# A change to a kernel

A Trainium2 kernel in raw Bass. Each change is traced through the code before it is run; then its result is given, and at the end why.

## The inputs

From the reference program:

~~~python
kernel_name = 'mk_gnn_preln_d4_gnn_r8_56a604'
~~~

The reference program's inputs, by name, type and shape:

~~~text
x: float32 [384, 512]
src: int32 [12672]
dst: int32 [12672]
edge_attr_128: float32 [12672, 128]
edge_type_2: int32 [12672]
L0_gnn_Wq: float32 [512, 512]
L0_gnn_Wk: float32 [512, 512]
L0_gnn_Wv: float32 [512, 512]
L0_gnn_bq: float32 [512]
L0_gnn_bk: float32 [512]
L0_gnn_bv: float32 [512]
L1_gnn_basis1: float32 [30, 512, 512]
L1_gnn_att1: float32 [2, 30]
L1_gnn_gate_w1: float32 [2, 512, 1]
L1_gnn_root1: float32 [512, 512]
L1_gnn_bias1: float32 [512]
L1_gnn_basis2: float32 [30, 512, 512]
L1_gnn_att2: float32 [2, 30]
L1_gnn_gate_w2: float32 [2, 512, 1]
L1_gnn_root2: float32 [512, 512]
L1_gnn_bias2: float32 [512]
L2_gnn_W1: float32 [512, 1024]
L2_gnn_att_src1: float32 [8, 128]
L2_gnn_att_dst1: float32 [8, 128]
L2_gnn_b1: float32 [1024]
L2_gnn_W2: float32 [1024, 512]
L2_gnn_att_src2: float32 [8, 64]
L2_gnn_att_dst2: float32 [8, 64]
L2_gnn_b2: float32 [512]
L3_gnn_W1: float32 [512, 640]
L3_gnn_b1: float32 [512]
L3_gnn_W2: float32 [512, 512]
L3_gnn_b2: float32 [512]
L3_gnn_W_ih: float32 [1536, 512]
L3_gnn_W_hh: float32 [1536, 512]
L3_gnn_b_ih: float32 [1536]
L3_gnn_b_hh: float32 [1536]
L3_gnn_gamma: float32 [512]
L3_gnn_beta: float32 [512]
L3_gnn_run_mean: float32 [512]
L3_gnn_run_var: float32 [512]
~~~

## The kernel

This version passes the check below. Parts that the changes do not touch are left out, as marked.

~~~python
from contextlib import ExitStack
import concourse.bass as bass
import concourse.mybir as mybir
from concourse.alu_op_type import AluOpType as ALU
ACT = mybir.ActivationFunctionType
AX_X = mybir.AxisListType.X
F32 = mybir.dt.float32
F32R = mybir.dt.float32r
BF16 = mybir.dt.bfloat16
F16 = mybir.dt.float16
I32 = mybir.dt.int32
P = 128
N = 384
NT = N // P
F = 512
FC = F // P
E = 12672
ET = E // P
ED = 128
HEADS = 8
D0 = F // HEADS
BASES = 30
REL = 2
LN_EPS = 1e-5
BN_EPS = 1e-5
SLOPE = 0.2
FAR = -1e30
C1, C2 = 128, 64
ROWS = 4
KP = BASES * ROWS
HALF = F // 2
SLOT = 2048
PM = SLOT // F
PB = HALF // ROWS // PM
TB = PB // 4
PS, DS = 3, 4
DB = BASES // 2
EB = 3
SR, VR = 6, 8
NB = 6
BW = N // NB
SLACK = 400
KEY = 1024
LB = 9
WIN = 96
STEP = 32
PAD = 16
LAG = 3
LC = 3
def blocks_of(t):
    per = E // NB
    return [m for m in range(NB) if P * t - SLACK < per * (m + 1) and P * (t + 1) + SLACK > per * m]
VISITS = [(t, m) for t in range(ET) for m in blocks_of(t)]
FIRST = [min(v for v, (t, b) in enumerate(VISITS) if b == m) for m in range(NB)]
LAST = [max(v for v, (t, b) in enumerate(VISITS) if b == m) for m in range(NB)]
PLAIN = [sum(1 for u in range(v + 1) if u not in LAST) for v in range(len(VISITS))]
UPTO = [max(v for v, (u, b) in enumerate(VISITS) if u == t) + 1 for t in range(ET)]
def build(nc, a, out):
    with ExitStack() as ctx:
        def sb(name, shape, dt=F32):
            return ctx.enter_context(nc.sbuf_tensor(name, shape, dt))
        def sem(name):
            return ctx.enter_context(nc.semaphore(name))
        ps = ctx.enter_context(nc.psum_tensor("ps", [P, 8, 512], F32))
        mixm = sb("mixm", [P, 26624])
        ring_d = mixm[:, 0:DS * SLOT].rearrange("p (k n) -> p k n", k=DS)
        ring_p = mixm[:, DS * SLOT:(DS + PS) * SLOT].rearrange("p (k n) -> p k n", k=PS)
        w_mix = [mixm[:, o:o + 4096] for o in (14336, 22528)]
        def w_rows(l, r, c):
            return w_mix[l][:, (r * FC + c) * F:(r * FC + c + 1) * F]
        node = sb("node", [P, 10752])
        roots = node[:, 0:4096].rearrange("p (l c n) -> p l c n", l=2, c=FC)
        wvm = node[:, 4096:5888].rearrange("p (c n) -> p c n", c=FC)
        wqkv = node[:, 5888:6656].rearrange("p (c n) -> p c n", c=FC)
        attT = node[:, 6656:7808].rearrange("p (t n) -> p t n", t=NT)
        qT = node[0:D0, 7808:8192]
# ... lines 77 to 97 left out
        mixc = sb("mixc", [P, 2, BASES, REL])
        spread = sb("spread", [P, 2, 192])
        gw = sb("gw", [P, 2, FC, REL])
        bqk = sb("bqk", [D0, 2])
        stats = sb("stats", [P, NT, 6])
        mv = sb("mv", [P, NT, 2])
# ... lines 104 to 113 left out
        gate = sb("gate", [P, NT, REL])
        ga_w = [mixm[:, 18432:22528].rearrange("p (c n) -> p c n", c=FC),
                mixm[:, 0:4096].rearrange("p (c n) -> p c n", c=2 * FC)]
        ga_wT = [mixm[:, 14336:18432].rearrange("p (j n) -> p j n", j=HEADS),
                 mixm[:, 4096:8192].rearrange("p (j n) -> p j n", j=FC)]
        ga_b = mixm[:, 8192:9728]
        C = [C1, C2]
# ... lines 121 to 163 left out
        with nc.sbuf_tensor("early", [P, 1472], F32) as early:
# ... lines 165 to 172 left out
        with nc.sbuf_tensor("mats", [P, 4, NT, N], F32) as mats:
# ... lines 174 to 179 left out
        nodes_dram = nc.dram_tensor("nodes_scratch", (N, F), F32, kind="Internal").ap()
        ld_x, ld_edge, ld_l0, ld_mixc, ld_l1 = (sem(f"ld_{n}") for n in ("x", "edge", "l0", "mixc", "l1"))
        ld_wvm, ld_row0 = sem("ld_wvm"), sem("ld_row0")
        ld_sp = sem("ld_sp")
        ld_p = [sem(f"ld_p{k}") for k in range(PS)]
        ld_d = [sem(f"ld_d{k}") for k in range(DS)]
        out_sem = sem("out_sem")
# ... lines 187 to 229 left out
        p_used = sem("p_used")
        w_cp = sem("w_cp")
        sp_ok = sem("sp_ok")
        x2_ok = sem("x2_ok")
        ld_ga = [sem("ld_ga0"), sem("ld_ga1")]
        ld_gaT = [sem("ld_gaT0"), sem("ld_gaT1")]
        ld_gaa = sem("ld_gaa")
# ... lines 237 to 294 left out
        gn_v = sem("gn_v")
        gn_s = sem("gn_s")
        out_ok = sem("out_ok")
        bank = [ps[:, b, :] for b in range(8)]
        def bank3(b, w):
            return bank[b][:, 0:NT * w].rearrange("p (t n) -> p t n", t=NT)
        def cols(t):
            return slice(t * P, (t + 1) * P)
        YB = [5, 0, 4, 5, 0, 4, 5, 0]
        OB = [1, 2, 3]
        def hx_banks(g):
            return ([0, 1, 2], 1) if g else ([0, 1, 2, 3, 6, 7], 2)
        mean = node[:, 5888:5888 + F - D0]
        grz = tmp[:, 0:4, :].rearrange("p (b a) n -> p b (a n)", b=2)
        gn = tmp[:, 4:6, :]
        gd = tmp[:, 6:8, :]
        GB = [1, 2, 3, 1, 2, 3, 1, 2, 3]
        block = ctx.enter_context(nc.Block())
        @block.sync
        def _(sp):
            sp.dma_start(edge_i[:], a["edge"]).then_inc(ld_edge, 16)
            sp.dma_start(x[:], a["x"]).then_inc(ld_x, 16)
            sp.dma_start(wqkv, a["wqkv"]).then_inc(ld_l0, 16)
            sp.dma_start(bqk[:], a["bqk"]).then_inc(ld_l0, 16)
            sp.dma_start(spread[0:KP], a["spread"]).then_inc(ld_sp, 16)
            def load_p(b):
                if b >= PS:
                    sp.wait_ge(p_used, b - PS + 1)
                sp.dma_start(ring_p[0:KP, b % PS, :], a["basis_p"][b]).then_inc(ld_p[b % PS], 16)
            load_p(0)
            sp.dma_start(wvm, a["wvm"]).then_inc(ld_wvm, 16)
            for b in range(1, PS):
                load_p(b)
            sp.dma_start(ga_a[0][:], a["ga_a1"]).then_inc(ld_gaa, 16)
            sp.wait_ge(set_ok, 1)
            for e in range(2):
                sp.dma_start(ga_a[1][e * C2:(e + 1) * C2, e], a["ga_a2"][:, e]).then_inc(ld_gaa, 16)
            sp.dma_start(gw[:], a["gw"]).then_inc(ld_l1, 16)
            sp.dma_start(rows[:, 1:3], a["rows"][1:3].partition_broadcast(P)).then_inc(ld_l1, 16)
            for b in range(PS, 8):
                load_p(b)
            sp.dma_start(roots, a["roots"]).then_inc(ld_l1, 16)
            for b in range(8, 24):
                load_p(b)
            sp.dma_start(ga_w[0], a["ga_w1"]).then_inc(ld_ga[0], 16)
            sp.wait_ge(rg_mm, NT)
            sp.dma_start(ga_wT[0], a["ga_w1T"]).then_inc(ld_gaT[0], 16)
            for b in range(24, 2 * PB):
                load_p(b)
            sp.dma_start(w1b[:], a["w1b"]).then_inc(ld_l3, 16)
            sp.dma_start(bn[:], a["bn"]).then_inc(ld_l3, 16)
            sp.wait_ge(p_used, 2 * PB)
            sp.dma_start(ga_b, a["ga_b"].partition_broadcast(P)).then_inc(ld_gab, 16)
            sp.dma_start(b1, a["b1"].partition_broadcast(P)).then_inc(ld_l3, 16)
            sp.wait_ge(mix_done, 4 * BASES)
            sp.dma_start(ga_wT[1], a["ga_w2T"]).then_inc(ld_gaT[1], 16)
            sp.dma_start(ga_w[1], a["ga_w2"]).then_inc(ld_ga[1], 16)
            sp.wait_ge(rg_mm, 2 * NT)
            sp.dma_start(w1a, a["w1a"]).then_inc(ld_l3, 16)
            sp.wait_ge(x2_ok, NT)
            sp.dma_start(b_hh, a["b_hh"].partition_broadcast(P)).then_inc(ld_l3, 16)
            sp.wait_ge(hx_mm, 2 * NT)
            sp.dma_start(w_hh, a["w_hh"]).then_inc(ld_l3, 16)
            sp.dma_start(w_ih, a["w_ih"]).then_inc(ld_ih, 16)
            sp.dma_start(w2, a["w2"]).then_inc(ld_ih, 16)
            sp.wait_ge(pv_used, 2 * HEADS)
            sp.dma_start(b_ih, a["b_ih"].partition_broadcast(P)).then_inc(ld_b3, 16)
            sp.wait_ge(ls_sum, 1)
            def edges(i, first):
                for m in range(LB // LC):
                    if not first:
                        sp.wait_ge(sum_ok, i * LB + (LC * m - LB + LC))
                    at = bass.ds(i * (LB // LC) + m, 1)
                    sp.dma_start(ea[:, m:m + 1, :], a["edge_attr"][:, at, :]).then_inc(ld_ea[m], 16)
                    sp.dma_start(idx[:, m:m + 1, :], a["src_idx"][:, at, :]).then_inc(ld_ea[m], 16)
# ... lines 370 to 379 left out
        def _(pool):
            nc.gpsimd.iota(iota32[:], [[1, N]], base=0, channel_multiplier=0,
                           allow_small_or_imprecise_dtypes=True)
            nc.gpsimd.iota(keys, [[KEY, 2], [1, N]], base=0, channel_multiplier=0,
                           allow_small_or_imprecise_dtypes=True)
            for f, end in ((lo_f, 0), (hi_f, 1)):
                t = 0
                while t < ET:
                    edge = min(blocks_of(t)) if end == 0 else max(blocks_of(t)) + 1
                    u = t
                    while u < ET and edge == (min(blocks_of(u)) if end == 0 else max(blocks_of(u)) + 1):
                        u += 1
                    nc.gpsimd.memset(f[:, t:u], float(BW * edge))
                    t = u
            nc.gpsimd.iota(start_f[:], [[STEP, ET // LB], [0, LB]], base=-PAD, channel_multiplier=0,
                           allow_small_or_imprecise_dtypes=True)
            nc.gpsimd.iota(pidx[:], [[0, 1]], base=0, channel_multiplier=1,
                           allow_small_or_imprecise_dtypes=True).then_inc(consts, 1)
            def load_d(k):
                if k >= DS:
                    pool.wait_ge(mix_done, 4 * (k - DS) + 4)
                pool.dma_start(ring_d[:, k % DS, :], a["basis_d"][k]).then_inc(ld_d[k % DS], 16)
            pool.wait_ge(ld_x, 16)
            pool.dma_start(rows[:, 0], a["rows"][0].partition_broadcast(P)).then_inc(ld_row0, 16)
            pool.dma_start(mixc[:], a["mixc"].partition_broadcast(P)).then_inc(ld_mixc, 16)
            pool.wait_ge(ld_l0, 32)
            for k in range(2 * DB):
                load_d(k)
            for n in range(2 * HEADS):
                pool.wait_ge(exg_ok, n + 1)
                hd = n % HEADS
                nc.gpsimd.tensor_tensor(ex[:, hd % 3], ex[:, hd % 3], cnt, ALU.mult).then_inc(pg_ok, 1)
            nc.gpsimd.memset(pool_mark[:], 0.0).then_inc(marks, 1)
            pool.wait_ge(pn_st, 16)
            def mark(n):
                pool.wait_ge(marks, n)
                nc.gpsimd.tensor_tensor(pool_mark[:], pool_mark[:], pool_mark[:], ALU.add).then_inc(marks, 1)
            def gathers(i, first):
                n = 1 if first else i * (LB + LB // LC) + (1 - LB)
                for q in range(LB):
                    if q % LC == 0:
                        pool.wait_ge(ld_ea[q // LC], i * 32 + 32)
                        mark(n)
                        n = n + 1
                    if not first:
                        pool.wait_ge(lo_ok, i * LB + (q - LB + 1))
                        mark(n)
                        n = n + 1
                    nc.gpsimd.indirect_dma_start(
                        out=got[:, q, :], out_offset=None, in_=nodes_dram,
                        in_offset=bass.IndirectOffsetOnAxis(ap=idx[:, q // LC, q % LC:q % LC + 1], axis=0)
                    ).then_inc(ld_got[q], 16)
            gathers(0, True)
            with pool.Fori(1, ET // LB) as i:
                gathers(i, False)
        @block.scalar
        def _(act):
            def ln_act(s, before=None):
                act.wait_ge(ln_var, s + 1)
                nc.scalar.activation(lnv[:], ve[:], ACT.Ln).then_inc(s_step, 1)
                act.wait_ge(s_step, (s if before is None else before) + 1)
                nc.scalar.activation(y0[:], lnv[:], ACT.Exp, scale=-0.5).then_inc(ln_y, 1)
                act.wait_ge(ln_scale, s + 1)
                for t in range(NT):
                    nc.scalar.activation(h[:, t, :], x[:, t, :], ACT.Relu, bias=nbias[:, t:t + 1],
                                         scale=rstd[:, t:t + 1]).then_inc(h_ok, 1)
            def hT_act(s):
                for c in (1, 3):
                    act.wait_ge(hT_mm, FC * s + c + 1)
                    nc.scalar.copy(hT[:, c, :], bank[c][:, 0:N]).then_inc(hT_s, 1)
            def rows_out(n):
                act.wait_ge(p_used, TB * (n + 1))
                l, q = divmod(n, HALF // 64)
                for r in range(REL):
                    to = w_rows(l, r, q // 2)[64 * (q % 2):64 * (q % 2) + 64, :]
                    nc.scalar.copy(to, bank[6 + n % 2][64 * r:64 * r + 64, :]).then_inc(w_cp, 1)
            def relational_act(l):
                act.wait_ge(gate_mm, l + 1)
                nc.scalar.activation(gate[:], bank3(4, REL), ACT.Sigmoid).then_inc(gate_ok, 1)
                for g in range(REL * FC):
                    act.wait_ge(yT_mm, REL * FC * l + g + 1)
                    nc.scalar.copy(yT[:, g, :], bank[YB[g]][:, 0:N]).then_inc(yT_ok, 1)
            ln_act(0)
            hT_act(0)
            act.wait_ge(ld_l0, 32)
            for n, (t_, b) in enumerate(((qT, 0), (kT, 1))):
                act.wait_ge(l0_mm, n + 1)
                nc.scalar.activation(t_, bank[b][0:D0, 0:N], ACT.Identity,
                                     bias=bqk[:, n:n + 1]).then_inc(qk_ok, 1)
            act.wait_ge(l0_mm, 4)
            nc.scalar.activation(mean, bank[3][:, 0:F - D0], ACT.Identity, scale=1.0 / N).then_inc(mean_ok, 1)
            def block_out(m):
                act.wait_ge(blk_mm, m + 1)
                half = slice(BW * (m % 2), BW * (m % 2) + BW)
                for e, cT in enumerate((c1T, c0T)):
                    nc.scalar.copy(cT[half, m // 2, :], bank[4 + m % 2][BW * e:BW * (e + 1), 0:N]).then_inc(blk_cp, 1)
            rows_out(0)
            block_out(0)
            block_out(1)
            rows_out(1)
            block_out(2)
            block_out(3)
            block_out(4)
            rows_out(2)
            block_out(5)
            for t in range(NT):
                act.wait_ge(cnt_mm, t + 1)
                nc.scalar.copy(cnt[:, t, :], bank[t][:, 0:N]).then_inc(cnt_ok, 1)
            for t in range(NT):
                act.wait_ge(sc_ok, t + 1)
                nc.scalar.activation(att[:, t, :], att[:, t, :], ACT.Exp, bias=smax[:, t:t + 1],
                                     scale=float(D0) ** -0.5, accum_out=ssum[:, t:t + 1]).then_inc(ex_ok, 1)
            act.wait_ge(deg_mm, 1)
            nc.scalar.copy(deg_row[:], bank[5][:, 0:N]).then_inc(deg_ok, 1)
            ln_act(1)
            rows_out(3)
            hT_act(1)
            relational_act(0)
            rows_out(4)
            rows_out(5)
            hT_act(2)
            rows_out(6)
            relational_act(1)
            rows_out(7)
            act.wait_ge(set_ok, 1)
            for g in range(2):
                act.wait_ge(wa_mm, g + 1)
                kc = FC * (g + 1)
                v = bank[4 + g][:, 0:kc * 16].rearrange("p (c e n) -> p c e n", c=kc, e=2)
                for e in range(2):
                    ins = nc.scalar.copy(wa[g][:, :, 32 * e:32 * e + 8], v[:, :, e, :])
                ins.then_inc(wa_ok, 1)
            def attention_act(g):
                nh = C[g]
                act.wait_ge(aT_mm, g + 1)
                nc.scalar.copy(aT, bank[4][0:40, 0:N]).then_inc(aT_ok, 1)
                nc.scalar.copy(aT_hi[:], bank[4][0:HEADS, 0:N]).then_inc(aT_ok, 1)
                banks, per = hx_banks(g)
                for n, b in enumerate(banks):
                    t, part = divmod(n, per)
                    act.wait_ge(hx_mm, (2 * NT if g else 0) + n + 1)
# ... lines 521 to 558 left out
            def window_out(i):
                act.wait_ge(scat, i * LB + LB)
                if not (isinstance(i, int) and i == 0):
                    act.wait_ge(z_used, i)
                nc.scalar.copy(zs, bank[7][0:WIN, :]).then_inc(z_ok, 1)
            def upper(i, first, width):
                for q in range(LB):
                    if width == WIN and q == 2 and not first:
                        window_out(i - 1)
                    act.wait_ge(sum_ok, i * LB + (q + 1))
                    if not (first and q < 3):
                        act.wait_ge(scat, i * LB + (q - 2))
                    nc.scalar.activation(m_hi[:, q % 3, :], got[:, q, :], ACT.Relu).then_inc(hi_ok, 1)
            def all_upper(width):
                upper(0, True, width)
                upper(1, False, width)
                with act.Fori(2, ET // LB) as i:
                    upper(i, False, width)
                if width == WIN:
                    window_out(ET // LB - 1)
# ... lines 579 to 589 left out
        def _(dve):
            steps = [0]
            def link(ins):
                steps[0] += 1
                ins.then_inc(v_step, 1)
                dve.wait_ge(v_step, steps[0])
            def ln_vec(s, fill=()):
                for t in range(NT):
                    ins = nc.vector.bn_stats(stats[:, t, :], x[:, t, :])
                link(ins)
                for t in range(NT):
                    ins = nc.vector.bn_aggr(mv[:, t, :], stats[:, t, :])
                link(ins)
                nc.vector.tensor_scalar(ve[:], mv[:, :, 1], LN_EPS, None, ALU.add).then_inc(ln_var, 1)
                for u in fill:
                    mix(u)
                dve.wait_ge(ln_y, s + 1)
                link(nc.vector.tensor_tensor(y1[:], y0[:], y0[:], ALU.mult))
                link(nc.vector.tensor_tensor(y1[:], y1[:], ve[:], ALU.mult))
                link(nc.vector.tensor_scalar(y1[:], y1[:], -0.5, 1.5, ALU.mult, ALU.add))
                link(nc.vector.tensor_tensor(rstd[:], y0[:], y1[:], ALU.mult))
                nc.vector.scalar_tensor_tensor(out=nbias[:], in0=mv[:, :, 0], scalar=-1.0, in1=rstd[:],
                                               op0=ALU.mult, op1=ALU.mult).then_inc(ln_scale, 1)
            def hT_vec(s):
                for c in (0, 2):
                    dve.wait_ge(hT_mm, FC * s + c + 1)
                    nc.vector.tensor_copy(hT[:, c, :], bank[c][:, 0:N]).then_inc(hT_v, 1)
            flat = mixc[:].rearrange("p l b r -> p (l b) r")
            def mix(u):
                layer, b = divmod(u, BASES)
                k = u // 2
                dve.wait_ge(ld_d[k % DS], 16 * (k // DS + 1))
                basis = ring_d[:, k % DS, (u % 2) * REL * F:(u % 2 + 1) * REL * F]
                for r in range(REL):
                    acc = w_mix[layer][:, (r * FC + 2) * F:(r * FC + 4) * F]
                    scale = flat[:, u:u + 1, r]
                    if b == 0:
                        nc.vector.tensor_scalar(acc, basis, scale, None, ALU.mult).then_inc(mix_done, 1)
                    else:
                        dve.wait_ge(mix_done, 2 * u + r - 1)
                        nc.vector.scalar_tensor_tensor(out=acc, in0=basis, scalar=scale, in1=acc,
                                                       op0=ALU.mult, op1=ALU.add).then_inc(mix_done, 1)
            def gated(l):
                dve.wait_ge(gate_ok, l + 1)
                for r in range(REL):
                    for t in range(NT):
                        nc.vector.tensor_scalar(gx[:, r, t, :], h[:, t, :], gate[:, t, r:r + 1], None,
                                                ALU.mult).then_inc(gx_ok, 1)
# ... lines 638 to 668 left out
            dve.wait_ge(ld_x, 16)
            ln_vec(0)
            dve.wait_ge(out_mm, 1)
            nc.vector.tensor_copy(outside_i[:], bank[5][:, 511:512]).then_inc(out_set, 1)
# ... lines 673 to 676 left out
            def make_s(k, at):
                nc.vector.tensor_scalar(oh_s[:, k, :], keys[:, 0, :], src_f[:, at], None, ALU.is_equal)
            def make_d(k, m, at):
                nc.vector.tensor_scalar(oh_d[:, k], keys[:, :, BW * m:BW * (m + 1)], v_f[:, at], None,
                                        ALU.is_equal).then_inc(oh_ok, 1)
            def visited(v):
                if v in LAST:
                    dve.wait_ge(blk_mm, LAST.index(v) + 1)
                else:
                    dve.wait_ge(oh_used, PLAIN[v])
            dve.wait_ge(out_set, 1)
            strays = dve.value_load(outside_i[0:1, 0:1])
            with dve.If(strays > 0):
                for m in range(NB):
                    for q in range(EB):
                        if m:
                            dve.wait_ge(oh_used, m * ET + q - EB + 1)
                        make_s(q, slice(q, q + 1))
                        make_d(q, m, slice(q, q + 1))
                    with dve.Fori(1, ET // EB) as i:
                        for q in range(EB):
                            dve.wait_ge(oh_used, i * EB + (m * ET + q - EB + 1))
                            make_s(q, bass.ds(i * EB + q, 1))
                            make_d(q, m, bass.ds(i * EB + q, 1))
            with dve.Else():
                for v, (t, m) in enumerate(VISITS):
                    if m == blocks_of(t)[0]:
                        if t >= SR:
                            visited(UPTO[t - SR] - 1)
                        make_s(t % SR, slice(t, t + 1))
                    if v >= VR:
                        visited(v - VR)
                    make_d(v % VR, m, slice(t, t + 1))
            def both_types(k):
                dve.wait_ge(blk_cp, 4 * (k + 1))
                nc.vector.tensor_tensor(cntT[:, k, :], c0T[:, k, :], c1T[:, k, :], ALU.add).then_inc(cntT_ok, 1)
            both_types(0)
            both_types(1)
            dve.wait_ge(ld_row0, 16)
            dve.wait_ge(l0_mm, 3)
            for t in range(NT):
                ins = nc.vector.tensor_tensor(v7[:, t, :], bank3(2, D0)[:, t, :], rows[:, 0, F - D0:F], ALU.add)
            ins.then_inc(v_ok, 1)
            both_types(2)
            for t in range(NT):
                dve.wait_ge(cnt_ok, t + 1)
                dve.wait_ge(sc_mm, t + 1)
                link(nc.vector.scalar_tensor_tensor(out=att[:, t, :], in0=cnt[:, t, :], scalar=0.5,
                                                    in1=bank[3 + t][:, 0:N], op0=ALU.is_gt, op1=ALU.mult))
                link(nc.vector.reduce_max(smax[:, t:t + 1], att[:, t, :], AX_X))
                nc.vector.tensor_scalar(smax[:, t:t + 1], smax[:, t:t + 1], -float(D0) ** -0.5, None,
                                        ALU.mult).then_inc(sc_ok, 1)
            dve.wait_ge(mean_ok, 1)
            link(nc.vector.tensor_tensor(mean, mean, rows[:, 0, 0:F - D0], ALU.add))
            for t in range(NT):
                nc.vector.tensor_tensor(x[:, t, 0:F - D0], x[:, t, 0:F - D0], mean, ALU.add)
            for j in range(NT):
                dve.wait_ge(attT_mm, j + 1)
                nc.vector.tensor_copy(attT[:, j, :], bank[j][:, 0:N]).then_inc(attT_ok, 1)
            dve.wait_ge(ex_ok, NT)
            link(nc.vector.reciprocal(srec[:], ssum[:]))
            dve.wait_ge(ld_mixc, 16)
            mix(0)
            dve.wait_ge(o7_mm, 1)
            for t in range(NT):
                ins = nc.vector.scalar_tensor_tensor(out=x[:, t, F - D0:F], in0=bank3(4, D0)[:, t, :],
                                                     scalar=srec[:, t:t + 1], in1=x[:, t, F - D0:F],
                                                     op0=ALU.mult, op1=ALU.add)
            link(ins)
            ln_vec(1, (1,))
            mix(2)
            hT_vec(1)
            mix(3)
            gated(0)
            dve.wait_ge(ld_l1, 48)
            for t in range(NT):
                nc.vector.tensor_tensor(x[:, t, :], x[:, t, :], rows[:, 2, :], ALU.add)
            for u in range(4, 34):
                mix(u)
            for t in range(NT):
                dve.wait_ge(rg_mm, t + 1)
                link(nc.vector.tensor_tensor(h[:, t, :], bank[OB[t]], rows[:, 1, :], ALU.add))
                nc.vector.tensor_scalar(h[:, t, :], h[:, t, :], 0.0, None, ALU.max).then_inc(h2_ok, 1)
            mix(34)
            hT_vec(2)
            mix(35)
            gated(1)
            for u in range(36, 60):
                mix(u)
            dve.wait_ge(yT_mm, 2 * REL * FC)
            for t in range(NT):
                nc.vector.tensor_tensor(cnt[:, t, cols(t)], cnt[:, t, cols(t)], ident[:], ALU.add)
                ins = nc.vector.tensor_tensor(cntT[:, t, cols(t)], cntT[:, t, cols(t)], ident[:], ALU.add)
            link(ins)
            nc.vector.tensor_scalar(far, cntT, 0.5, FAR, ALU.is_lt, ALU.mult)
            nc.vector.memset(hx[0][:, :, :, C1], 1.0)
            for t in range(NT):
                dve.wait_ge(rg_mm, NT + t + 1)
                nc.vector.tensor_tensor(x[:, t, :], x[:, t, :], bank[OB[t]], ALU.add).then_inc(x2_ok, 1)
            dve.wait_ge(x2_ok, NT)
            ln_vec(2)
            hT_vec(3)
            def attention_vec(g):
# ... lines 780 to 855 left out
            link(ins)
            ln_vec(3)
            hT_vec(4)
            dve.wait_ge(bn_y, 1)
# ... lines 860 to 887 left out
            def lower(i, q):
                dve.wait_ge(hi_ok, i * LB + (q + 1))
                nc.vector.scalar_tensor_tensor(out=m_lo[:, q % 3, :], in0=got[:, q % LB, :], scalar=0.0,
                                               in1=m_hi[:, q % 3, :].bitcast(F32), op0=ALU.max,
                                               op1=ALU.subtract).then_inc(lo_ok, 1)
            def messages(i, first, width):
                d = dstw_f if width == WIN else dst_f
                for q in range(LB):
                    dve.wait_ge(ld_got[q], i * 16 + 16)
                    dve.wait_ge(pre_mm, i * LB + (q + 1))
                    nc.vector.tensor_tensor(got[:, q, :], got[:, q, :], bank[4 + q % 3], ALU.add).then_inc(sum_ok, 1)
                    if not (first and q < 3):
                        dve.wait_ge(scat, i * LB + (q - 2))
                    nc.vector.tensor_scalar(oh_r[:, q % 3, 0:width], iota32[:, 0:width],
                                            d[:, bass.ds(i * LB + q, 1)], None, ALU.is_equal)
                    if not (first and q < 1):
                        lower(i, q - 1)
            def all_messages(width):
                messages(0, True, width)
                with dve.Fori(1, ET // LB) as i:
                    messages(i, False, width)
# ... lines 909 to 939 left out
        def _(pe):
            def chain(o, pairs, first=True, last=True):
                for n, (l, r) in enumerate(pairs):
                    ins = nc.tensor.matmul(o, l, r, start=first and n == 0, stop=last and n == len(pairs) - 1)
                return ins
            def transpose_h():
                for c in range(FC):
                    for t in range(NT):
                        ins = nc.tensor.transpose(bank[c][:, cols(t)], h[:, t, cols(c)], ident[:])
                    ins.then_inc(hT_mm, 1)
            def attention_vectors(g):
                pe.wait_ge(ld_gaT[g], 16)
                if g == 0:
                    pe.wait_ge(ld_gaa, 48)
                    v = bank[4][:, 0:FC * 16].rearrange("p (c e n) -> p c e n", c=FC, e=2)
                    for c in range(FC):
                        for hd in range(HEADS):
                            ins = nc.tensor.matmul(v[:, c, :, hd], ga_wT[0][:, hd, cols(c)], ga_a[0][:, hd, :],
                                                   start=True, stop=True)
                else:
                    v = bank[5][:, 0:2 * FC * 16].rearrange("p (c e n) -> p c e n", c=2 * FC, e=2)
                    for c in range(2 * FC):
                        for j in range(FC):
                            ins = nc.tensor.matmul(v[:, c, :, 2 * j:2 * j + 2].rearrange("p s e -> p e s"),
                                                   ga_wT[1][:, j, cols(c)], ga_a[1][:, :, j, :],
                                                   start=True, stop=True)
                ins.then_inc(wa_mm, 1)
            def mix_rows(b):
                n = b // TB
                if b == 0:
                    pe.wait_ge(ld_sp, 16)
                if b % TB == 0 and n >= 2:
                    pe.wait_ge(w_cp, REL * (n - 1))
                pe.wait_ge(ld_p[b % PS], 16 * (b // PS + 1))
                for m in range(PM):
                    j = b % TB * PM + m
                    ins = nc.tensor.matmul(bank[6 + n % 2],
                                           spread[0:KP, b // PB, 60 - ROWS * j:188 - ROWS * j],
                                           ring_p[0:KP, b % PS, m * F:(m + 1) * F], start=j == 0, stop=j == 15)
                ins.then_inc(p_used, 1)
            def relational(l, fill):
                pe.wait_ge(hT_v, 2 * (l + 2))
                pe.wait_ge(hT_s, 2 * (l + 2))
                pe.wait_ge(ld_l1, 48)
                for t in range(NT):
                    ins = chain(bank3(4, REL)[:, t, :], [(hT[:, c, cols(t)], gw[:, l, c, :]) for c in range(FC)])
                ins.then_inc(gate_mm, 1)
                for t in range(NT):
                    chain(bank[OB[t]], [(hT[:, c, cols(t)], roots[:, l, c, :]) for c in range(FC)], last=False)
                pe.wait_ge(gx_ok, REL * NT * (l + 1))
                if l == 0:
                    pe.wait_ge(deg_ok, 1)
                for g in range(REL * FC):
                    r, c = divmod(g, FC)
                    cT = (c0T, c1T)[r]
                    if g >= 3:
                        pe.wait_ge(yT_ok, REL * FC * l + g - 2)
                    chain(bank[YB[g]][:, 0:N], [(gx[:, r, j, cols(c)], cT[:, j, :]) for j in range(NT)]
                          ).then_inc(yT_mm, 1)
                for b in fill:
                    mix_rows(b)
                pe.wait_ge(yT_ok, REL * FC * (l + 1))
                if l == 1:
                    attention_vectors(0)
                def products(c, last=False):
                    for t in range(NT):
                        ins = chain(bank[OB[t]], [(yT[:, r * FC + c, cols(t)], w_rows(l, r, c)) for r in range(REL)],
                                    first=False, last=last)
                        if last:
                            ins.then_inc(rg_mm, 1)
                for c in range(2):
                    pe.wait_ge(w_cp, REL * (4 * l + 2 * c + 2))
                    products(c)
                pe.wait_ge(mix_done, 2 * BASES * (l + 1))
                products(2)
                products(3, True)
            pe.wait_ge(ident_ok, 1)
            pe.wait_ge(out_cnt, 1)
            nc.tensor.matmul(bank[5][:, 511:512], ones[:], outside[:], start=True, stop=True).then_inc(out_mm, 1)
            pe.wait_ge(h_ok, NT)
            transpose_h()
            pe.wait_ge(hT_v, 2)
            pe.wait_ge(hT_s, 2)
            pe.wait_ge(ld_l0, 32)
            for n in range(2):
                chain(bank[n][0:D0, 0:N], [(wqkv[:, c, D0 * n:D0 * (n + 1)], hT[:, c, :]) for c in range(FC)]
                      ).then_inc(l0_mm, 1)
            for t in range(NT):
                ins = chain(bank3(2, D0)[:, t, :], [(hT[:, c, cols(t)], wqkv[:, c, 2 * D0:3 * D0])
                                                    for c in range(FC)])
            ins.then_inc(l0_mm, 1)
            mix_rows(0)
            pe.wait_ge(hsum_ok, 1)
            pe.wait_ge(ld_wvm, 16)
            chain(bank[3][:, 0:F - D0], [(hsum[:, c:c + 1].to_broadcast([P, P]), wvm[:, c, :])
                                         for c in range(FC)]).then_inc(l0_mm, 1)
            def zeros(banks, first):
                for b in banks:
                    ins = nc.tensor.matmul(bank[b], zero[:, 0:1].to_broadcast([P, P]),
                                           zero[:, 0:1].to_broadcast([P, 512]), start=first, stop=not first)
                return ins
            def count(s, k, m, first, last):
                for_s, for_d = oh_s[:, s, :], oh_d[:, k].rearrange("p e n -> p (e n)")
                return nc.tensor.matmul(bank[4 + m % 2][:, 0:N], for_d, for_s, start=first, stop=last)
            pe.wait_ge(out_set, 1)
            strays = pe.value_load(outside_i[0:1, 0:1])
            with pe.If(strays > 0):
                early_rows = {0: range(1, 4), 2: range(4, 8), 5: range(8, 12)}
                for m in range(NB):
                    for b in early_rows.get(m, ()):
                        mix_rows(b)
                    if m >= 2:
                        pe.wait_ge(blk_cp, 2 * (m - 1))
                    zeros([4 + m % 2], True)
                    with pe.Fori(0, ET // EB) as i:
                        for q in range(EB):
                            pe.wait_ge(oh_ok, i * EB + (m * ET + q + 1))
                            count(q, q, m, False, False).then_inc(oh_used, 1)
                    zeros([4 + m % 2], False).then_inc(blk_mm, 1)
            with pe.Else():
                mix_rows(1)
                mix_rows(2)
                for v, (t, m) in enumerate(VISITS):
                    if v == FIRST[m] and m >= 2:
                        pe.wait_ge(blk_cp, 2 * (m - 1))
                    pe.wait_ge(oh_ok, v + 1)
                    ins = count(t % SR, v % VR, m, v == FIRST[m], v == LAST[m])
                    ins.then_inc(blk_mm if v == LAST[m] else oh_used, 1)
                    if v + 1 == UPTO[t] and t % 10 == 9:
                        mix_rows(3 + t // 10)
            pe.wait_ge(qk_ok, 2)
            pe.wait_ge(mean_ok, 1)
            pe.wait_ge(v_ok, 1)
            for k in range(NT):
                pe.wait_ge(cntT_ok, k + 1)
                for t in range(NT):
                    ins = nc.tensor.transpose(bank[t][:, cols(k)], cntT[:, k, cols(t)], ident[:])
                    if k == NT - 1:
                        ins.then_inc(cnt_mm, 1)
                pe.wait_ge(blk_cp, (4, 10, 12)[k])
                nc.tensor.matmul(bank[3 + k][:, 0:N], qT[:, cols(k)], kT, start=True, stop=True).then_inc(sc_mm, 1)
            mix_rows(12)
            pe.wait_ge(cnt_ok, NT)
            pe.wait_ge(ex_ok, NT)
            for j in range(NT):
                for t in range(NT):
                    ins = nc.tensor.transpose(bank[j][:, cols(t)], att[:, t, cols(j)], ident[:])
                ins.then_inc(attT_mm, 1)
            mix_rows(13)
            pe.wait_ge(attT_ok, NT)
            for t in range(NT):
                ins = chain(bank3(4, D0)[:, t, :], [(attT[:, j, cols(t)], v7[:, j, :]) for j in range(NT)])
            ins.then_inc(o7_mm, 1)
            chain(bank[5][:, 0:N], [(ones[:], cnt[:, t, :]) for t in range(NT)]).then_inc(deg_mm, 1)
            for b in (14, 15, 16):
                mix_rows(b)
            pe.wait_ge(h_ok, 2 * NT)
            transpose_h()
            mix_rows(17)
            relational(0, range(18, 24))
            mix_rows(24)
            mix_rows(25)
            pe.wait_ge(h2_ok, NT)
            transpose_h()
            mix_rows(26)
            mix_rows(27)
            relational(1, range(28, 32))
            attention_vectors(1)
            def attention(g):
                nh, kc, inT = C[g], FC * (g + 1), (oT if g else hT)
                done = g * HEADS
                pe.wait_ge(wa_ok, 2)
                chain(bank[4][0:40, 0:N], [(wa[g][:, c, :], inT[:, c, :]) for c in range(kc)]).then_inc(aT_mm, 1)
                pe.wait_ge(aT_ok, 2 * g + 1)
                for t in range(NT):
                    ins = nc.tensor.transpose(bank3(5, 40)[:, t, :], aT[:, cols(t)], ident[0:40, 0:40])
                ins.then_inc(ac_mm, 1)
                pe.wait_ge(ld_ga[g], 16)
                banks, per = hx_banks(g)
                pe.wait_ge(aT_ok, 2 * g + 2)
                pe.wait_ge(aT_lo_ok, g + 1)
                steps = [(n, c) for n in range(len(banks)) for c in range(kc)]
                share = -(-len(steps) // HEADS)
                for hd in range(HEADS):
                    if hd == 1:
                        pe.wait_ge(ac_ok, g + 1)
                    if hd >= 2:
                        pe.wait_ge(far_ok, done + hd - 1)
                    chain(bank[4 + hd % 2][:, 0:N], [(pick[0:HEADS, hd:hd + 1].to_broadcast([HEADS, P]), s_)
                                                     for s_ in (aT_hi[:], aT_lo[:])]).then_inc(as_mm, 1)
                    for n, c in steps[hd * share:(hd + 1) * share]:
                        t, part = divmod(n, per)
                        ins = nc.tensor.matmul(bank[banks[n]], inT[:, c, cols(t)],
                                               ga_w[g][:, c, part * F:(part + 1) * F], start=c == 0, stop=c == kc - 1)
                        if c == kc - 1:
                            ins.then_inc(hx_mm, 1)
                pe.wait_ge(rc_ok, g + 1)
                for t in range(NT):
                    ins = nc.tensor.transpose(bank[4][0:64, cols(t)],
                                              rcols[:, t].rearrange("p e n -> p (e n)").bitcast(F32), ident[:])
                ins.then_inc(rT_mm, 1)
                pe.wait_ge(rT_ok, g + 1)
                pe.wait_ge(hx_ok, 2 * NT + g * NT)
                def row_terms(hd):
                    n = done + hd
                    if hd >= 2:
                        pe.wait_ge(lr_ok, n - 1)
                    for e in range(2):
                        both = slice(32 * e, 32 * e + 2 * HEADS)
                        nc.tensor.matmul(bank[4 + 2 * e + hd % 2][:, 0:N],
                                         pick[both, hd:hd + 1].to_broadcast([2 * HEADS, P]),
                                         rT[both, :], start=True, stop=True).then_inc(rb_mm, 1)
                row_terms(0)
                row_terms(1)
                for hd in range(HEADS):
                    n = done + hd
                    if hd + 2 < HEADS:
                        row_terms(hd + 2)
                    pe.wait_ge(pg_ok, n + 1)
                    if n >= 2:
                        pe.wait_ge(pv_used, n - 1)
                    o = bank3(hd % 2, nh + 1)
                    for j in range(NT):
                        ins = chain(o[:, j, :], [(ex[:, hd % 3, t, cols(j)], hx[g][:, t, hd, :])
                                                 for t in range(NT)])
                    ins.then_inc(pv_mm, 1)
# ... lines 1166 to 1200 left out
            def edge_part(i, q, first):
                if q % LC == 0:
                    pe.wait_ge(ld_ea[q // LC], i * 32 + 32)
                if not (first and q < 3):
                    pe.wait_ge(sum_ok, i * LB + (q - 2))
                nc.tensor.matmul(bank[4 + q % 3], ea[:, q // LC, cols(q % LC)], w1b[:], start=True, stop=True
                                 ).then_inc(pre_mm, 1)
            def scatter_all(i, q):
                pe.wait_ge(lo_ok, i * LB + (q + 1))
                for c in range(FC):
                    for m in (m_hi, m_lo):
                        ins = nc.tensor.matmul(bank[c][:, PAD:PAD + N], m[:, q % 3, cols(c)], oh_r[:, q % 3, :],
                                               start=False, stop=False)
                ins.then_inc(scat, 1)
            def scatter(i, q):
                if q == 0 and not (isinstance(i, int) and i == 0):
                    pe.wait_ge(z_ok, i)
                pe.wait_ge(lo_ok, i * LB + (q + 1))
                for m in (m_hi, m_lo):
                    ins = nc.tensor.matmul(bank[7][0:WIN, :], oh_r[:, q % 3, 0:WIN], m[:, q % 3, :],
                                           start=m is m_hi and q == 0, stop=m is m_lo and q % LB == LB - 1)
                ins.then_inc(scat, 1)
            def sums_all():
# ... lines 1224 to 1233 left out
            def sums_windows():
                def add_window(i):
                    pe.wait_ge(z_ok, i + 1)
                    for c in range(FC):
                        ins = nc.tensor.matmul(bank[c][:, bass.ds(i * STEP, WIN)], zs[:, cols(c)],
                                               ident[0:WIN, 0:WIN], start=False, stop=False)
                    ins.then_inc(z_used, 1)
                def turn(i, first):
                    for q in range(LB):
                        edge_part(i, q, first)
                        if not (first and q < LAG):
                            scatter(i, q - LAG)
                        if q == 4 and not first:
                            add_window(i - 1)
                turn(0, True)
# ... lines 1249 to 1265 left out
            for t in range(NT):
                for e in range(3):
                    if t == 2 and e == 2:
                        pe.wait_ge(gs_v, 1)
                    chain(bank[(3 + 3 * t + e) % 8], [(mT[:, c, cols(t)], w_ih[:, c, e * F:(e + 1) * F])
                                                      for c in range(FC)]).then_inc(gi_mm, 1)
def kernel(**inputs):
# ... lines 1273 to 1275 left out
    def get(name):
        return np.asarray(inputs[name])
    def chunks(w):
        return w.reshape(-1, P, w.shape[1]).transpose(1, 0, 2)
    def by_rows(basis):
        return basis.reshape(BASES, PB, PM, ROWS, F).transpose(1, 3, 0, 2, 4).reshape(PB, KP, SLOT)
    def by_pairs(basis):
        return basis.reshape(DB, 2, 2, P, F).transpose(0, 3, 1, 2, 4).reshape(DB, P, SLOT)
    basis = [get("L1_gnn_basis1"), get("L1_gnn_basis2")]
    spread = np.zeros((ROWS, BASES, 2, 3, 64), np.float32)
    for l in range(2):
        for i in range(ROWS):
            spread[i, :, l, 0:REL, 60 + i] = get(f"L1_gnn_att{l + 1}").T
    spread = spread.reshape(KP, 2, 192)
    lay = {
        "x": chunks(get("x")),
        "edge": np.stack([get(n).reshape(ET, P).T for n in ("src", "dst", "edge_type_2")], axis=1),
        "wqkv": chunks(np.concatenate([get(f"L0_gnn_W{n}")[:, F - D0:] for n in "qkv"], axis=1)),
        "bqk": np.stack([get("L0_gnn_bq")[F - D0:], get("L0_gnn_bk")[F - D0:]], axis=1),
        "wvm": chunks(get("L0_gnn_Wv")[:, :F - D0]),
        "rows": np.stack([get("L0_gnn_bv"), get("L1_gnn_bias1"), get("L1_gnn_bias2")]),
        "mixc": np.stack([get("L1_gnn_att1").T, get("L1_gnn_att2").T]),
        "gw": np.stack([get(f"L1_gnn_gate_w{l}")[:, :, 0].reshape(REL, FC, P).transpose(2, 1, 0) for l in (1, 2)], axis=1),
        "roots": np.stack([chunks(get("L1_gnn_root1")), chunks(get("L1_gnn_root2"))], axis=1),
        "spread": spread,
        "basis_p": np.concatenate([by_rows(b[:, :HALF]) for b in basis]),
        "basis_d": np.concatenate([by_pairs(b[:, HALF:]) for b in basis]),
        "ga_w1": chunks(get("L2_gnn_W1")),
        "ga_w1T": chunks(get("L2_gnn_W1").T),
        "ga_w2": chunks(get("L2_gnn_W2")),
# ... lines 1306 to 1323 left out
    for name, v in lay.items():
        v = np.ascontiguousarray(v)
        arrays[f"{name}_dram"] = v
        aps[name] = nc.dram_tensor(f"{name}_dram", v.shape, mybir.dt.from_np(v.dtype), kind="ExternalInput").ap()
    out = nc.dram_tensor("out_dram", (N, F), F32, kind="ExternalOutput").ap()
# ... lines 1329 to 1332 left out
~~~

## The check

Each version is built for the chip and then run in the instruction-level simulator with its race detector on. The run must end, and the outputs must be finite and agree with the reference within bounds. A version can fail by a data race, a semaphore race, a deadlock, NaN or inf, wrong values, a read of memory that it has not written, or a refusal by the build. The simulator fills memory that was never written with NaN and refuses most reads of bytes that still belong to an earlier tile.

## Change 1, to the kernel above

~~~diff
--- before.py
+++ after.py
@@ -314,17 +314,17 @@
         def _(sp):
             sp.dma_start(edge_i[:], a["edge"]).then_inc(ld_edge, 16)
             sp.dma_start(x[:], a["x"]).then_inc(ld_x, 16)
-            sp.dma_start(wqkv, a["wqkv"]).then_inc(ld_l0, 16)
-            sp.dma_start(bqk[:], a["bqk"]).then_inc(ld_l0, 16)
-            sp.dma_start(spread[0:KP], a["spread"]).then_inc(ld_sp, 16)
             def load_p(b):
                 if b >= PS:
                     sp.wait_ge(p_used, b - PS + 1)
                 sp.dma_start(ring_p[0:KP, b % PS, :], a["basis_p"][b]).then_inc(ld_p[b % PS], 16)
+            sp.dma_start(spread[0:KP], a["spread"]).then_inc(ld_sp, 16)
             load_p(0)
+            sp.dma_start(wqkv, a["wqkv"]).then_inc(ld_l0, 16)
+            sp.dma_start(bqk[:], a["bqk"]).then_inc(ld_l0, 16)
+            load_p(1)
             sp.dma_start(wvm, a["wvm"]).then_inc(ld_wvm, 16)
-            for b in range(1, PS):
-                load_p(b)
+            load_p(2)
             sp.dma_start(ga_a[0][:], a["ga_a1"]).then_inc(ld_gaa, 16)
             sp.wait_ge(set_ok, 1)
             for e in range(2):
@@ -334,9 +334,11 @@
             for b in range(PS, 8):
                 load_p(b)
             sp.dma_start(roots, a["roots"]).then_inc(ld_l1, 16)
+            sp.dma_start(ga_w[0], a["ga_w1"]).then_inc(ld_ga[0], 16)
             for b in range(8, 24):
                 load_p(b)
-            sp.dma_start(ga_w[0], a["ga_w1"]).then_inc(ld_ga[0], 16)
+            for b in range(8, 24):
+                load_p(b)
             sp.wait_ge(rg_mm, NT)
             sp.dma_start(ga_wT[0], a["ga_w1T"]).then_inc(ld_gaT[0], 16)
             for b in range(24, 2 * PB):
@@ -402,7 +404,7 @@
             pool.wait_ge(ld_x, 16)
             pool.dma_start(rows[:, 0], a["rows"][0].partition_broadcast(P)).then_inc(ld_row0, 16)
             pool.dma_start(mixc[:], a["mixc"].partition_broadcast(P)).then_inc(ld_mixc, 16)
-            pool.wait_ge(ld_l0, 32)
+            pool.wait_ge(ld_wvm, 16)
             for k in range(2 * DB):
                 load_d(k)
             for n in range(2 * HEADS):
@@ -479,8 +481,8 @@
             rows_out(1)
             block_out(2)
             block_out(3)
+            rows_out(2)
             block_out(4)
-            rows_out(2)
             block_out(5)
             for t in range(NT):
                 act.wait_ge(cnt_mm, t + 1)
@@ -489,13 +491,13 @@
                 act.wait_ge(sc_ok, t + 1)
                 nc.scalar.activation(att[:, t, :], att[:, t, :], ACT.Exp, bias=smax[:, t:t + 1],
                                      scale=float(D0) ** -0.5, accum_out=ssum[:, t:t + 1]).then_inc(ex_ok, 1)
+            rows_out(3)
             act.wait_ge(deg_mm, 1)
             nc.scalar.copy(deg_row[:], bank[5][:, 0:N]).then_inc(deg_ok, 1)
             ln_act(1)
-            rows_out(3)
             hT_act(1)
+            rows_out(4)
             relational_act(0)
-            rows_out(4)
             rows_out(5)
             hT_act(2)
             rows_out(6)
@@ -698,6 +700,9 @@
                             dve.wait_ge(oh_used, i * EB + (m * ET + q - EB + 1))
                             make_s(q, bass.ds(i * EB + q, 1))
                             make_d(q, m, bass.ds(i * EB + q, 1))
+                dve.wait_ge(ld_mixc, 16)
+                for u in range(8):
+                    mix(u)
             with dve.Else():
                 for v, (t, m) in enumerate(VISITS):
                     if m == blocks_of(t)[0]:
@@ -707,6 +712,10 @@
                     if v >= VR:
                         visited(v - VR)
                     make_d(v % VR, m, slice(t, t + 1))
+                    if v + 1 == UPTO[t] and t % 12 == 11:
+                        if t == 11:
+                            dve.wait_ge(ld_mixc, 16)
+                        mix(t // 12)
             def both_types(k):
                 dve.wait_ge(blk_cp, 4 * (k + 1))
                 nc.vector.tensor_tensor(cntT[:, k, :], c0T[:, k, :], c1T[:, k, :], ALU.add).then_inc(cntT_ok, 1)
@@ -735,23 +744,22 @@
                 nc.vector.tensor_copy(attT[:, j, :], bank[j][:, 0:N]).then_inc(attT_ok, 1)
             dve.wait_ge(ex_ok, NT)
             link(nc.vector.reciprocal(srec[:], ssum[:]))
-            dve.wait_ge(ld_mixc, 16)
-            mix(0)
+            mix(8)
             dve.wait_ge(o7_mm, 1)
             for t in range(NT):
                 ins = nc.vector.scalar_tensor_tensor(out=x[:, t, F - D0:F], in0=bank3(4, D0)[:, t, :],
                                                      scalar=srec[:, t:t + 1], in1=x[:, t, F - D0:F],
                                                      op0=ALU.mult, op1=ALU.add)
             link(ins)
-            ln_vec(1, (1,))
-            mix(2)
+            ln_vec(1, (9,))
+            mix(10)
             hT_vec(1)
-            mix(3)
+            mix(11)
             gated(0)
             dve.wait_ge(ld_l1, 48)
             for t in range(NT):
                 nc.vector.tensor_tensor(x[:, t, :], x[:, t, :], rows[:, 2, :], ALU.add)
-            for u in range(4, 34):
+            for u in range(12, 34):
                 mix(u)
             for t in range(NT):
                 dve.wait_ge(rg_mm, t + 1)
@@ -1016,6 +1024,7 @@
             pe.wait_ge(ident_ok, 1)
             pe.wait_ge(out_cnt, 1)
             nc.tensor.matmul(bank[5][:, 511:512], ones[:], outside[:], start=True, stop=True).then_inc(out_mm, 1)
+            mix_rows(0)
             pe.wait_ge(h_ok, NT)
             transpose_h()
             pe.wait_ge(hT_v, 2)
@@ -1028,7 +1037,7 @@
                 ins = chain(bank3(2, D0)[:, t, :], [(hT[:, c, cols(t)], wqkv[:, c, 2 * D0:3 * D0])
                                                     for c in range(FC)])
             ins.then_inc(l0_mm, 1)
-            mix_rows(0)
+            mix_rows(1)
             pe.wait_ge(hsum_ok, 1)
             pe.wait_ge(ld_wvm, 16)
             chain(bank[3][:, 0:F - D0], [(hsum[:, c:c + 1].to_broadcast([P, P]), wvm[:, c, :])
@@ -1044,7 +1053,7 @@
             pe.wait_ge(out_set, 1)
             strays = pe.value_load(outside_i[0:1, 0:1])
             with pe.If(strays > 0):
-                early_rows = {0: range(1, 4), 2: range(4, 8), 5: range(8, 12)}
+                early_rows = {0: range(2, 4), 2: range(4, 8), 4: range(8, 12), 5: range(12, 14)}
                 for m in range(NB):
                     for b in early_rows.get(m, ()):
                         mix_rows(b)
@@ -1057,16 +1066,14 @@
                             count(q, q, m, False, False).then_inc(oh_used, 1)
                     zeros([4 + m % 2], False).then_inc(blk_mm, 1)
             with pe.Else():
-                mix_rows(1)
-                mix_rows(2)
                 for v, (t, m) in enumerate(VISITS):
                     if v == FIRST[m] and m >= 2:
                         pe.wait_ge(blk_cp, 2 * (m - 1))
                     pe.wait_ge(oh_ok, v + 1)
                     ins = count(t % SR, v % VR, m, v == FIRST[m], v == LAST[m])
                     ins.then_inc(blk_mm if v == LAST[m] else oh_used, 1)
-                    if v + 1 == UPTO[t] and t % 10 == 9:
-                        mix_rows(3 + t // 10)
+                    if v + 1 == UPTO[t] and t % 8 == 7:
+                        mix_rows(2 + t // 8)
             pe.wait_ge(qk_ok, 2)
             pe.wait_ge(mean_ok, 1)
             pe.wait_ge(v_ok, 1)
@@ -1078,32 +1085,31 @@
                         ins.then_inc(cnt_mm, 1)
                 pe.wait_ge(blk_cp, (4, 10, 12)[k])
                 nc.tensor.matmul(bank[3 + k][:, 0:N], qT[:, cols(k)], kT, start=True, stop=True).then_inc(sc_mm, 1)
-            mix_rows(12)
+            mix_rows(14)
             pe.wait_ge(cnt_ok, NT)
             pe.wait_ge(ex_ok, NT)
             for j in range(NT):
                 for t in range(NT):
                     ins = nc.tensor.transpose(bank[j][:, cols(t)], att[:, t, cols(j)], ident[:])
                 ins.then_inc(attT_mm, 1)
-            mix_rows(13)
+            mix_rows(15)
             pe.wait_ge(attT_ok, NT)
             for t in range(NT):
                 ins = chain(bank3(4, D0)[:, t, :], [(attT[:, j, cols(t)], v7[:, j, :]) for j in range(NT)])
             ins.then_inc(o7_mm, 1)
             chain(bank[5][:, 0:N], [(ones[:], cnt[:, t, :]) for t in range(NT)]).then_inc(deg_mm, 1)
-            for b in (14, 15, 16):
+            for b in (16, 17, 18):
                 mix_rows(b)
             pe.wait_ge(h_ok, 2 * NT)
             transpose_h()
-            mix_rows(17)
-            relational(0, range(18, 24))
-            mix_rows(24)
-            mix_rows(25)
+            mix_rows(19)
+            relational(0, range(20, 26))
+            mix_rows(26)
             pe.wait_ge(h2_ok, NT)
             transpose_h()
-            mix_rows(26)
             mix_rows(27)
-            relational(1, range(28, 32))
+            mix_rows(28)
+            relational(1, range(29, 32))
             attention_vectors(1)
             def attention(g):
                 nh, kc, inT = C[g], FC * (g + 1), (oT if g else hT)
~~~

### Trace

1. Hunks in order.
 - sync prologue: reorders wqkv, bqk, spread, load_p(0..2) and wvm. Touches ld_l0, ld_sp, ld_p, ld_wvm.
 - sync middle: `ga_w[0]` (mixm 18432:22528) moves before the loads of 8..23, and `for b in range(8, 24): load_p(b)` now stands twice. Touches ring_p, ld_p, p_used.
 - pool: ld_l0 32 becomes ld_wvm 16 before load_d.
 - scalar: rows_out(2), (3) and (4) move earlier. Touches w_cp, banks 6 and 7.
 - vector: mix(0..7) move into both branches; later mixes are renumbered. Touches w_mix, mix_done, ld_d.
 - tensor: mix_rows are renumbered and moved earlier; fills become 20..25 and 29..31. Touches banks 6 and 7, ring_p, p_used, ld_p, w_cp.

2. Constants: HALF = 256, PM = 4, PB = 16, TB = 4, ET = 99, PS = 3. There are 32 row blocks. Block b uses slot b % 3.

3. Prologue. mix_rows(0) now runs before the wait on h_ok. It waits `ld_sp` 16 and ld_p[0] 16, and its output is bank 6. SP issues spread and load_p(0) with only the edge and x loads ahead, none of which needs PE. The transposes after it use banks 0 to 3. That move is closed by `pe.wait_ge(ld_p[b % PS], ...)`.

4. Pool. wvm is issued after load_p(1) and needs no wait, so ld_wvm reaches 16. load_d(0..3) then run, and load_d(4) waits mix_done 4, which mix(0) and mix(1) give. No circle there.

5. Vector mixes in the Else branch: t % 12 == 11 holds for t = 11, 23, ..., 95, eight values, so mix(0) to mix(7). The If branch also does range(8). Then come 8, 9, 10, 11 and 12..33. Every u from 0 to 59 occurs once. In mix(4), `dve.wait_ge(mix_done, 2 * u + r - 1)` asks for 7 and 8, supplied by earlier mixes. Before mix(0), ld_mixc is waited for in both branches. The count holds.

6. Tensor numbering. In Else, t = 7, 15, ..., 95 gives mix_rows 2 to 13. In If, 2..3, 4..7, 8..11 and 12..13 give the same set. After that come 14, 15, 16..18, 19, 20..25, 26, 27, 28 and 29..31. Each block occurs once.

7. Do the moved rows_out block ACT? rows_out(2) waits p_used 12, given by mix_rows(11) at t = 79. block_out(3) precedes it on ACT, so the visit opening block 5 finds blk_cp 8. mix_rows(12) at t = 87 needs w_cp 4 from rows_out(0) and (1); rows_out(1) needs mix_rows(7), at t = 47. rows_out(3) waits p_used 16, given by mix_rows(15), which PE reaches after ex_ok, and ex_ok is issued before rows_out(3). rows_out(4) waits 20, given by mix_rows(19) ahead of relational(0). Nothing circular.

8. The moved ga_w[0] load writes mixm 18432:22528. That lies between w_mix[0] (14336 to 18432) and w_mix[1] (from 22528), and above ring_p, which ends at 14336. Whether an early view shares those columns is among left-out allocation lines, so nothing is concluded.

9. The doubled loop. Which wait guards the second pass? In load_p the only guard is `sp.wait_ge(p_used, b - PS + 1)`. First pass, b = 8 waits 6; middle, b = 15 waits 13; last, b = 23 waits 21. These are right for a ring of three, as blocks through b-3 have been read. At the end slots 0, 1 and 2 hold or receive blocks 21, 22 and 23. The second pass begins at b = 8, waiting p_used 6. p_used is already at least 21, so the wait falls through.

10. Where does that copy land? 8 % 3 = 2, the slot load_p(23) has just been told to fill. The two DMAs are issued one after the other by SP with no wait on ld_p[2] between them. The Trainium skill's DMA page states that two DMAs through the same engine or queue are not ordered and that the completion semaphore must be waited on. Thus block 23's write and the second block 8's write into `ring_p[0:KP, 2, :]` are two unordered writes of the same bytes.

11. Do readers close it? No. The second b = 9 waits p_used 7 and writes slot 0, holding block 21; b = 10 waits 8 and writes slot 1, holding block 22. With p_used only known to be 21, mix_rows(21) and mix_rows(22) may not have read them. The PE reads of ring_p have nothing that orders them before these writes. All later second-pass waits ask for at most 21, so all sixteen copies can go out at once, and 8, 11, 14, 17, 20 and 23 all write slot 2 together.

12. Does a hang come earlier? relational(0, range(20, 26)) includes mix_rows(24), while load_p(24) stands after `sp.wait_ge(rg_mm, NT)`, and rg_mm rises only after this fill. mix_rows(24) wants ld_p[0] at 144. The first passes give 8 increments (blocks 0, 3, ..., 21), 128. The second pass adds 9, 12, 15, 18 and 21, so the total reaches 208 and the wait passes, on stale blocks. Likewise mix_rows(25) on ld_p[1] is met by extras. The hang is hidden, and the values of the mixed weights would be wrong.

13. Semaphore side: mix_rows(23) waits ld_p[2] at 128, which the extra copies' increments can help meet while block 23 is still in flight. This is a genuine second fault. It follows from the same extra DMAs, whose colliding writes go to memory before their completion increments arrive.

14. Weighing: the prologue, pool, scalar and vector moves hold. The repeated loop is certain on every schedule, being straight-line code on SP. What is met first should be the unordered writes to ring_p by the second load of block 8 against block 23. The ambiguous ld_p waits come next, then wrong values from mix_rows(24). The forecast is a data race.

Verdict before the run: it fails with a data race (chance of passing: 2 in 100).

### Result

The version failed with a data race.

~~~text
RaceCondition: Single-core race (core 0)
WRITE(mixm) without proper synchronization with prior op WRITE(mixm) that updates ld_p2 to 128, but this WRITE only waited on ld_p2 >= 112. Both are SDMA packets (numbered per (queue, engine) ring, over the whole run, in the order their producers registered them): prior is packets on HWDGE queue of SP (qSPDynamicHW) engines 0,1,2,3,4,5,6,7,8,9,10,11,12,13,14 (#36 on engine 0); current is packets on HWDGE queue of SP (qSPDynamicHW) engines 0,1,2,3,4,5,6,7,8,9,10,11,12,13,14 (#37 on engine 0): same ring (engine 0), but no packet from #36 up to (not including) #37 carries DMB or WB, and a bit on  [cut]
Prior Instruction I-110 :  SP DMACopy wait:S[p_used]>=21 out=[dt.float32@mixm_set+12288:[[26624, 120], [1, 2048]]] in=[dt.float32@basis_p_dram_set+5652480:[[2048, 120], [1, 2048]]] queue=qSPDynamicHW mode=Copy oob_is_err=True cce_op=AluOpType.bypass single_packet=False ant_dge_precooked=True  update:S[ld_p2]+=16
Current Instruction I-112 :  SP DMACopy wait:S[p_used]>=6 out=[dt.float32@mixm_set+12288:[[26624, 120], [1, 2048]]] in=[dt.float32@basis_p_dram_set+1966080:[[2048, 120], [1, 2048]]] queue=qSPDynamicHW mode=Copy oob_is_err=True cce_op=AluOpType.bypass single_packet=False ant_dge_precooked=True  update:S[ld_p2]+=16
~~~

## Trying a fix

Steps 9 to 11 found it: I-110 (`p_used` >= 21) is load_p(23), I-112 (`p_used` >= 6) the repeated load_p(8), both at `mixm` offset 12288. The message's reason is cut. A repair must drop the repeats and issue 24 and 25 before `rg_mm`, for step 12.

~~~diff
--- before.py
+++ after.py
@@ -338,9 +338,9 @@
             for b in range(8, 24):
                 load_p(b)
-            for b in range(8, 24):
+            for b in range(24, 26):
                 load_p(b)
             sp.wait_ge(rg_mm, NT)
             sp.dma_start(ga_wT[0], a["ga_w1T"]).then_inc(ld_gaT[0], 16)
-            for b in range(24, 2 * PB):
+            for b in range(26, 2 * PB):
                 load_p(b)
             sp.dma_start(w1b[:], a["w1b"]).then_inc(ld_l3, 16)
~~~

Every block is loaded once, behind the ring's own wait. Blocks 24 and 25 wait for `p_used` 22 and 23, which mix_rows(21) and mix_rows(22) give inside the fill, so `rg_mm` can rise; `ld_p[0]` reaches exactly 144. Block 26 is first needed after that fill. The remaining risk is likely a view in left-out lines that shares columns with the earlier `ga_w[0]` load or rows_out(4), though the run met no such race before the ring's. A pass is expected. Chance of passing: 90 in 100.

The patched version passed the check.

The pass confirms the load order: loads 24 and 25 now precede the `rg_mm` wait. It is a cure, adding no excess order, though not run on a chip. "A repair must drop the repeats and issue 24 and 25 before `rg_mm`" is too strict in its second half: taking mix_rows(24) and mix_rows(25) out of the fill and placing them after relational(0) would also avoid the hang of step 12. "Every block is loaded once, behind the ring's own wait" is false for blocks 0 to 2, which `if b >= PS` exempts. The left-out view was a guess. The unselected `strays` branch stays untested.

## Why change 1 failed

The deciding rule is the one that step 10 takes from the Trainium skill's DMA page: a later write is not ordered after an earlier write by sharing one queue, and here the earlier DMA's completion, `ld_p[2]` at 128, had not been awaited. Before the change each block was loaded once, so the `p_used` threshold rose with b and vouched for the slot's last reader. On a chip the final bytes of slot 2 are undetermined.

The trace in hindsight. Steps 9 and 10 decided it, and both hold: the wait of the repeated block 8 is already met, and its copy lands in the slot of block 23.

Step 12's hidden hang is real arithmetic, but no run reached it: the failing run stopped earlier, and the patched version loads 24 and 25 before the `rg_mm` wait. Step 13's ambiguous counts go with the extra copies. The pass also supports, together and in the simulator, for the branch that the inputs took, the moves of steps 3 to 7 and the earlier `ga_w[0]` load, which step 8 left open because allocation lines are left out.

To carry over. When a ring-buffer load loop is edited, check that each load waits for the last reader of what its slot then holds: a threshold such as `p_used >= b - PS + 1` protects a slot only while b advances with every load, and a repeated index passes it at once. A block that is meant to be loaded again needs a wait that covers the last reader of what its slot then holds; a threshold taken from its block index does not give that. Check too that each block a fill reads is loaded before any wait that only the end of that fill can meet.
